# A change to a kernel

A Trainium2 kernel in raw Bass. Each change is traced through the code before it is run; then its result is given, and at the end why.

## The inputs

From the reference program:

~~~python
kernel_name = 'mk_gnn_preln_d1_gnn_r64_6adb9f'
_drawn_inputs = setup_inputs
def setup_inputs(seed: int=0):
    np.random.seed(seed)
    _w = jnp.asarray
    def _rec_inputs():
        import jax
        import jax.numpy as jnp
        _gk = jax.random.key(seed)
        x = -0.000202 + 1 * jax.random.normal(jax.random.fold_in(_gk, 1), (50000, 128), jnp.float32)
        src = jax.random.randint(jax.random.fold_in(_gk, 2), (12500,), 0, 50000, jnp.int32)
        dst = jax.random.randint(jax.random.fold_in(_gk, 3), (12500,), 0, 50000, jnp.int32)
        _o = jnp.argsort(dst, stable=True)
        src = src[_o]
        dst = dst[_o]
        return (x, src, dst)
    x, src, dst = _rec_inputs()
    def _L0_gnn_setup():
        import jax, jax.numpy as jnp
        import numpy as np
        N, E, D_IN, H, D_OUT = (50000, 25000, 128, 512, 128)
        def _gin_agg(x, edge_index):
            src, dst = (edge_index[0], edge_index[1])
            return x + jax.ops.segment_sum(x[src], dst, num_segments=N)
        key = jax.random.key(seed)
        ks = jax.random.split(key, 10)
        feature = jax.random.normal(ks[0], (N, D_IN), dtype=jnp.float32)
        edge_index = jax.random.randint(ks[1], (2, E), 0, N, dtype=jnp.int64)
        def lin(k, fan_in, fan_out):
            kw, kb = jax.random.split(k)
            bound = 1.0 / np.sqrt(fan_in)
            w = jax.random.uniform(kw, (fan_in, fan_out), jnp.float32, -bound, bound)
            b = jax.random.uniform(kb, (fan_out,), jnp.float32, -bound, bound)
            return (w, b)
        w1, b1 = lin(ks[2], D_IN, H)
        w2, b2 = lin(ks[3], H, H)
        w3, b3 = lin(ks[4], H, H)
        w4, b4 = lin(ks[5], H, D_OUT)
        return {'feature': feature, 'edge_index': edge_index, 'w1': w1, 'b1': b1, 'w2': w2, 'b2': b2, 'w3': w3, 'b3': b3, 'w4': w4, 'b4': b4}
    _L0_gnn_all = _L0_gnn_setup()
    _L0_gnn_in = {k: v for k, v in _L0_gnn_all.items() if k in ('w1', 'b1', 'w2', 'b2', 'w3', 'b3', 'w4', 'b4')}
    del _L0_gnn_all
    return {'x': x, 'src': src, 'dst': dst, 'L0_gnn_w1': _L0_gnn_in['w1'], 'L0_gnn_b1': _L0_gnn_in['b1'], 'L0_gnn_w2': _L0_gnn_in['w2'], 'L0_gnn_b2': _L0_gnn_in['b2'], 'L0_gnn_w3': _L0_gnn_in['w3'], 'L0_gnn_b3': _L0_gnn_in['b3'], 'L0_gnn_w4': _L0_gnn_in['w4'], 'L0_gnn_b4': _L0_gnn_in['b4']}
def setup_inputs(seed=0):
    import zlib
    import numpy as np
    out = dict(_drawn_inputs(seed))
    spreads = {}
    factors = {'L0_gnn_b1': 8.0, 'L0_gnn_b2': 7.789, 'L0_gnn_b3': 5.893}
    for name, (base, spread) in spreads.items():
        noise = np.random.default_rng([zlib.crc32(name.encode()), seed]).standard_normal(out[name].shape)
        drawn = base * np.exp(spread * noise) if base else spread * noise
        out[name] = jnp.asarray(drawn.astype(out[name].dtype))
    for name, factor in factors.items():
        out[name] = (out[name] * factor).astype(out[name].dtype)
    return out
~~~

## The kernel

This version passes the check below. Parts that the changes do not touch are left out, as marked.

~~~python
from contextlib import ExitStack
import concourse.bass as bass
from concourse import mybir
P = 128
ROWS = 512
SUB = ROWS // P
EPS = 1e-5
F32 = mybir.dt.float32
F32R = mybir.dt.float32r
I32 = mybir.dt.int32
ALU = mybir.AluOpType
ACT = mybir.ActivationFunctionType
def wait(engine, sem, value):
    if isinstance(value, int) and value <= 0:
        return
    engine.wait_ge(sem, value)
def gnn_kernel(nc, x, src, dst, w1, b1, w2, b2, w3, b3, w4, b4, out):
    N, D = x.shape
    E = src.shape[0]
    H = w1.shape[1]
    KC = H // P
    T = -(-N // ROWS)
    TE = -(-E // P)
    TE2 = TE + TE % 2
    TE4 = (TE + 2 + 3) // 4 * 4
    LAST_E = E - (TE - 1) * P
    TRASH = N
# ... lines 28 to 35 stand in the diff
    agg_table = nc.dram_tensor("agg_table", [SUM_ROWS, D], F32).ap()
    key_rows = nc.dram_tensor("key_rows", [TE4 * P], F32).ap()
    win_rows = nc.dram_tensor("win_rows", [TE4 * P], F32).ap()
    ctx = ExitStack()
    with ctx:
        def sb(name, shape, dt=F32):
            return ctx.enter_context(nc.sbuf_tensor(name, shape, dt))
        def sem(name):
            return ctx.enter_context(nc.semaphore(name))
        w_hi = {n: sb(f"w{n}_hi", [P, s], F32R) for n, s in ((1, H), (2, KC * H), (3, KC * H), (4, KC * D))}
        w_lo = {n: sb(f"w{n}_lo", [P, s], F32R) for n, s in ((1, H), (2, KC * H), (3, KC * H), (4, KC * D))}
        NB = 3 * KC + 1
        b_nat = sb("b_nat", [NB, P])
        b_cols = sb("b_cols", [P, NB])
        b1_col, b2_col, b3_col = (b_cols[:, k * KC:(k + 1) * KC] for k in range(3))
        b4_col = b_cols[:, 3 * KC:NB]
        b3_row = sb("b3_row", [P, H])
# ... lines 53 to 58 stand in the diff
        agg_in = sb("agg_in", [P, 2, SUB * D])
        h0 = sb("h0", [P, 2, SUB * D])
        hT_hi = sb("hT_hi", [P, 2, ROWS], F32R)
        hT_lo = sb("hT_lo", [P, 2, ROWS], F32R)
# ... lines 63 to 77 left out
        key_all = sb("key_all", [P, TE4])
        win_all = sb("win_all", [P, TE4])
        edge_no = sb("edge_no", [P, TE4])
        src_f = sb("src_f", [P, TE4])
        src_all = sb("src_all", [P, TE4], I32)
        dst_all = sb("dst_all", [P, TE4], I32)
        from_all = sb("from_all", [P, TE4], I32)
        rep_all = sb("rep_all", [P, TE4], I32)
        nat = sb("nat", [P, 6, P])
        nat_i = sb("nat_i", [P, 2, P], I32)
        bad = sb("bad", [P, 4])
# ... lines 89 to 94 stand in the diff
        from_f = sb("from_f", [P, TE4])
        trash = sb("trash", [P, 1])
        e_key = sb("e_key", [P, 2])
        e_cnt = sb("e_cnt", [P, 3])
        e_from = [sb(f"e_from{q}", [P, 1], I32) for q in range(4)]
        e_dst = [sb(f"e_dst{q}", [P, 1], I32) for q in range(4)]
        e_rep = [sb(f"e_rep{q}", [P, 1], I32) for q in range(4)]
        e_row = sb("e_row", [P, 4, P])
        e_eq = sb("e_eq", [P, 2, 3, P], F32R)
        e_junk = sb("e_junk", [P, P])
# ... lines 105 to 121 left out
        f_res = [h0[:, 0, q * D:(q + 1) * D] for q in range(2)]
        f_out = [x_res[:, 0, q * D:(q + 1) * D] for q in range(2)]
        c_tot = agg_in[:, 0, :]
        w_raw = {1: x_res[:, 0, :], 2: z_out[:, 0, :], 3: z_out[:, 1, :], 4: x_res[:, 1, :]}
# ... lines 126 to 141 stand in the diff
        e_summed, e_sum_ready = sem("e_summed"), sem("e_sum_ready")
        scattered = [sem(f"scattered{q}") for q in range(2)]
        x_loaded = [sem(f"x_loaded{q}") for q in range(2)]
# ... lines 145 to 157 left out
        waited = sem("waited")
# ... lines 159 to 172 left out
        def apart(engine):
            engine.sem_inc(waited, 1)
        def node_rows(table, n):
            base = N - ROWS if isinstance(n, int) and n == T - 1 else n * ROWS
            return table[bass.ds(base, ROWS), :].rearrange("(p j) f -> p (j f)", j=SUB)
        def filled(n, q):
            return 8 * (n - q) + 16
        def node_loop(engine, body):
            for i in range(FIRST, LOOP0):
                body(i, i % 2)
            with engine.Fori(LOOP0, LOOP1, 2) as i:
                body(i, LOOP0 % 2)
                body(i + 1, 1 - LOOP0 % 2)
            for i in range(LOOP1, T + 3):
# ... lines 187 to 204 stand in the diff
            if o_exists(o) and (not isinstance(o, int) or o >= E0):
                with engine.If(general_case < 1):
# ... lines 207 to 212 stand in the diff
            return not isinstance(e, int) or 0 <= e < TE4
        def filled4(n, r):
            return 4 * (n - r) + 16
        def quad_loop(engine, body):
# ... lines 217 to 224 left out
        def is_general(engine):
            engine.wait_ge(setup_done, 1)
            return engine.value_load(general_i[0:1, 0:1], min_val=0, max_val=1)
# ... lines 228 to 232 left out
        def tail_sync(sp):
            general_case = is_general(sp)
            with sp.If(general_case > 0):
                sp.dma_start(z_sums.rearrange("(p r) f -> p r f", p=P),
                             zeros[:, None, 0:H].broadcast_to([P, SUM_ROWS // P, H])).then_inc(c_zeroed, 16)
                def key_load(o):
                    sp.wait_ge(c_idx, o + 1)
                    sp.dma_start(e_row[:, 0, :], key_rows[None, bass.ds(o * P, P)].broadcast_to([P, P]))\
# ... lines 241 to 246 stand in the diff
                    wait(sp, t_eq, s - 3)
                    sp.dma_start(e_row[:, r, :], win_rows[None, bass.ds(s * P, P)].broadcast_to([P, P]))\
                      .then_inc(t_row[r], 16)
            quad_loop(sp, step)
        def tail_pool(pool):
            for n in (T - 2, T - 1):
                pool.wait_ge(out_stored[n % 2], filled(n, n % 2))
                pool.wait_ge(z_stored[n % 2], filled(n, n % 2))
            def step(s, r, summed):
# ... lines 256 to 283 left out
            general_case = is_general(pool)
            with pool.If(general_case > 0):
                def add(o):
# ... lines 287 to 303 left out
        def tail_act(act):
            general_case = is_general(act)
            with act.If(general_case > 0):
                def add(o):
# ... lines 308 to 312 left out
            def step(s, r):
                if t_exists(s):
                    act.wait_ge(t_g[r], filled4(s, r))
                    wait(act, t_sum_ps, s - 2)
                    act.activation(g_hi[r], g_in[r], ACT.Copy).then_inc(t_hi, 1)
                e, q = s - 2, r % 2
                if t_exists(e):
                    act.wait_ge(t_tr_ps, e + 1)
                    wait(act, t_o_ps, e - 1)
                    act.activation(f_hi[q], X[q][:, :], ACT.Relu).then_inc(t_a_hi, 1)
            quad_loop(act, step)
        def tail_dve(dve):
            general_case = is_general(dve)
            with dve.If(general_case > 0):
                def add(o):
# ... lines 328 to 383 left out
        def tail_pe(pe, product):
            general_case = is_general(pe)
            with pe.If(general_case > 0):
                def add(o):
# ... lines 388 to 392 left out
            def step(s, r):
                q = r % 2
                e = s - 2
                if t_exists(e):
                    pe.wait_ge(t_pre, e + 1)
                    wait(pe, t_a_lo, e - 1)
                    for c in range(KC):
                        last = pe.transpose(X[q][:, c * P:(c + 1) * P], f_pre[q][:, c * P:(c + 1) * P], ident[:, :])
                    last.then_inc(t_tr_ps, 1)
                e = s - 3
                if t_exists(e):
                    pe.wait_ge(t_a_lo, e + 1)
                    wait(pe, t_res, e - 1)
                    product(X[3 - q][:, 0:D], lambda a, k: (f_hi, f_lo)[a][1 - q][:, k * P:(k + 1) * P],
                            lambda b, k: (w_hi, w_lo)[b][4][:, k * D:(k + 1) * D], KC).then_inc(t_o_ps, 1)
                e = s - 1
                if t_exists(e):
                    pe.wait_ge(t_lo, s + 1 if t_exists(s) else TE4)
                    pe.wait_ge(t_eq, e + 1)
                    wait(pe, t_sum, e - 1)
                    blocks = [d for d in (-1, 0, 1) if t_exists(e + d)]
                    for d in blocks:
                        for m, part in enumerate((g_hi, g_lo)):
                            last = pe.matmul(Y[1 - q][:, :], e_eq[:, 1 - q, d + 1, :], part[(r + 3 + d) % 4],
                                             start=(d == blocks[0] and m == 0), stop=(d == blocks[-1] and m == 1))
                    last.then_inc(t_sum_ps, 1)
            quad_loop(pe, step)
        @block.sync
        def _(sp):
            sp.wait_ge(pool_const, 2)
            for k, table in enumerate((dst, src)):
                sp.dma_start(nat_i[0:TE - 1, k, :], table[0:(TE - 1) * P].rearrange("(t c) -> t c", c=P))\
# ... lines 425 to 451 stand in the diff
            def load_agg(n, q):
                wait(sp, hT_ps, n - 1)
                o = min(n + LAG, TE2 - 1) if isinstance(n, int) else n + LAG
                odd = o % 2 if isinstance(n, int) else q
                sp.wait_ge(scattered[odd], filled(o, odd))
                sp.dma_start(agg_in[:, q, :], node_rows(agg_table, n)).then_inc(agg_loaded[q], 16)
            def store_z(n, q):
                sp.wait_ge(z_copied, SUB * (n + 1))
                if isinstance(n, int) and n == T - 1:
                    sp.wait_ge(z_stored[1 - q], filled(T - 2, 1 - q))
                sp.dma_start(node_rows(z_table, n), z_out[:, q, :]).then_inc(z_stored[q], 16)
            def load_res(n, q):
                wait(sp, out_stored[q], filled(n, q) - 16)
                sp.dma_start(x_res[:, q, :], node_rows(x, n)).then_inc(res_loaded[q], 16)
            def store_out(n, q):
                sp.wait_ge(out_ready, n + 1)
                if isinstance(n, int) and n == T - 1:
                    sp.wait_ge(out_stored[1 - q], filled(T - 2, 1 - q))
                sp.dma_start(node_rows(out, n), x_res[:, q, :]).then_inc(out_stored[q], 16)
# ... lines 471 to 480 stand in the diff
                if exists(i + 3):
                    load_agg(i + 3, 1 - q)
                if exists(i - 3):
                    store_out(i - 3, 1 - q)
# ... lines 485 to 487 left out
        def _(pool):
            pool.iota(nat_i[0:TE4, 0, :], pattern=[[1, P]], base=N - (TE - 1) * P, channel_multiplier=P)\
                .then_inc(pool_const, 1)
            pool.memset(nat_i[0:TE4, 1, :], 0).then_inc(pool_const, 1)
# ... lines 492 to 512 stand in the diff
                wait(pool, e_nmr, o - 1)
# ... lines 514 to 530 stand in the diff
                pool.tensor_tensor(rstd[:, q, :], mv[:, q, :, 1], half_neg[:, 0:SUB], ALU.pow).then_inc(root_ready, 1)
            def node_add(n, q):
                pool.wait_ge(h0_ready, n + 1)
                pool.wait_ge(agg_loaded[q], filled(n, q))
                pool.tensor_tensor(agg_in[:, q, :], agg_in[:, q, :], h0[:, q, :], ALU.add).then_inc(h1_ready, 1)
            def low_h2(n, c, q):
# ... lines 537 to 543 stand in the diff
                if exists(i):
# ... lines 545 to 570 stand in the diff
                act.activation(e_h[:, q, :], e_x[:, q, :], ACT.Relu, bias=e_rstd[:, q, 1:2], scale=e_rstd[:, q, 0:1])\
                   .then_inc(e_h_ready, 1)
                act.wait_ge(e_h_ready, o + 1)
                wait(act, e_summed, o - 1)
                act.activation(e_h_hi[:, q, :], e_h[:, q, :], ACT.Copy).then_inc(e_hi_ready, 1)
            def edge_sum(o, q):
                act.wait_ge(e_summed, o + 1)
                wait(act, scattered[q], filled(o, q) - 16)
                act.activation(e_sum[:, q, :], HB[:, 0:D], ACT.Copy).then_inc(e_sum_ready, 1)
# ... lines 580 to 586 stand in the diff
                for j in (2 * half, 2 * half + 1):
                    last = act.activation(h0[:, q, j * D:(j + 1) * D], x_in[:, q, j * D:(j + 1) * D], ACT.Relu,
# ... lines 589 to 591 left out
            def upper_hT(n, q):
                act.wait_ge(hT_ps, n + 1)
                wait(act, l1_ps, KC * (n - 1))
                act.activation(hT_hi[:, q, :], HB[:, :], ACT.Copy).then_inc(hT_hi_ready, 1)
# ... lines 596 to 598 left out
            def upper_1(n, c, q):
                act.wait_ge(r1_ready, KC * n + c + 1)
                wait(act, l2_ps, KC * (n - 1))
                act.activation(a1_hi[:, q, c, :], L1B[:, :], ACT.Copy).then_inc(a1_hi_ready, 1)
# ... lines 603 to 624 left out
            def step(i, q):
# ... lines 626 to 656 left out
        def _(dve):
            chain = [0]
            def link(instruction):
# ... lines 660 to 728 stand in the diff
                dve.wait_ge(e_stat, 2 * o + 1)
                wait(dve, e_root, o - 1)
                apart(dve)
                dve.bn_aggr(e_mv[:, q, 0:2], e_bn[:, :]).then_inc(e_stat, 1)
                dve.wait_ge(e_stat, 2 * o + 2)
                dve.tensor_scalar(e_mv[:, q, 2:3], e_mv[:, q, 1:2], EPS, None, ALU.add).then_inc(e_var, 1)
            def edge_bias(o, q):
                dve.wait_ge(e_root, o + 1)
                wait(dve, e_h_ready, o - 1)
                dve.scalar_tensor_tensor(e_rstd[:, q, 1:2], e_mv[:, q, 0:1], -1.0, e_rstd[:, q, 0:1],
                                         ALU.mult, ALU.mult).then_inc(e_nmr, 1)
            def edge_low(o, q):
                dve.wait_ge(e_hi_ready, o + 1)
                wait(dve, e_summed, o - 1)
                dve.tensor_tensor(e_h_lo[:, q, :], e_h[:, q, :], e_h_hi[:, q, :].bitcast(F32), ALU.subtract)\
                   .then_inc(e_lo_ready, 1)
            def edge_norm(o, q):
# ... lines 746 to 752 stand in the diff
                    last = dve.bn_stats(bn[:, j, :], x_in[:, q, j * D:(j + 1) * D])
                last.then_inc(n_stat, 1)
# ... lines 755 to 762 left out
                dve.tensor_scalar(mv[:, q, :, 1], mv[:, q, :, 1], EPS, None, ALU.add).then_inc(var_ready, 1)
# ... lines 764 to 787 left out
            def copy_z(n, j, q):
                dve.wait_ge(z_ps, SUB * n + j + 1)
                wait(dve, zT_ps, KC * (n - 1))
                wait(dve, z_stored[q], filled(n, q) - 16)
# ... lines 792 to 796 left out
            def add_res(n, q):
                dve.wait_ge(o_ps, n + 1)
# ... lines 799 to 806 stand in the diff
                        low_1(i + 1, c, 1 - q)
                    if c == 0 and exists(i + 3):
# ... lines 809 to 834 left out
        def _(pe):
            PARTS = ((0, 0), (0, 1), (1, 0))
            def product(ps, left, right, ks):
                for k in range(ks):
                    for m, (a, b) in enumerate(PARTS):
                        last = pe.matmul(ps, left(a, k), right(b, k), start=(k == 0 and m == 0),
                                         stop=(k == ks - 1 and m == 2))
# ... lines 842 to 862 stand in the diff
                edge = min(n + E0, TE2 - 1) if isinstance(n, int) else n + E0
                pe.wait_ge(e_sum_ready, edge + 1)
                for j in range(SUB):
# ... lines 866 to 916 left out
            def step(i, q):
                if isinstance(i, int) and i == FIRST:
                    pe.wait_ge(w_low, 4)
                for c in range(KC):
                    if exists(i + 1):
                        layer1(i + 1, c, 1 - q)
                    if exists(i):
                        layer2(i, c, q)
                    if exists(i - 2):
                        transpose_z(i - 2, c, q)
                    if exists(i - 1):
                        layer3(i - 1, c, 1 - q)
                    if c == 0 and exists(i - 3):
                        layer4(i - 3, 3)
                    if c > 0 and exists(i - 2):
                        layer4(i - 2, c - 1)
                    if c == 1 and exists(i + 2):
                        transpose_in(i + 2, q)
                    if c == 2 and exists(i - 3):
                        transpose_out(i - 3, i + 3 if exists(i + 2) else T)
                    if c == 3:
                        newest = min(i, T + 2) - 3 if isinstance(i, int) else i - 3
                        edge_part(pe, general_case, edge_product(newest), i + E0 + 3, 1 - q)
# ... lines 940 to 957 left out
~~~

## The check

Each version is built for the chip and then run in the instruction-level simulator with its race detector on. The run must end, and the outputs must be finite and agree with the reference within bounds. A version can fail by a data race, a semaphore race, a deadlock, NaN or inf, wrong values, a read of memory that it has not written, or a refusal by the build. The simulator fills memory that was never written with NaN and refuses most reads of bytes that still belong to an earlier tile.

## Change 1, to the kernel above

~~~diff
--- before.py
+++ after.py
@@ -28,8 +28,13 @@
     SUM_ROWS = -(-(N + P) // P) * P
     E0, LAG = 4, 2
     FIRST, LOOP0 = -4, 4
-    LOOP1 = LOOP0 + (TE2 - (E0 + 4) - LOOP0) // 2 * 2
+    LEAD = 4
+    ZERO_FIRST = 2 * LEAD
+    ZERO_LATE = SUM_ROWS // ROWS - 2
+    AHEAD = ZERO_FIRST - FIRST
+    LOOP1 = LOOP0 + (ZERO_LATE - AHEAD - LOOP0) // 2 * 2
     assert D == P and H % P == 0 and SUB == KC == 4 and TE4 <= P and T >= 16 and TE4 >= 20
+    assert SUM_ROWS % ROWS == 0 and E0 <= LEAD and AHEAD >= E0 + 3 + LEAD and LOOP1 <= TE2 - (E0 + 4)
     assert LOOP0 + 2 <= LOOP1 <= T - 3 and TE2 + LAG <= T + E0 + 3 and (TE2 - E0) % 2 == 0
     z_table = nc.dram_tensor("z_table", [N, H], F32).ap()
     z_sums = nc.dram_tensor("z_sums", [SUM_ROWS, H], F32).ap()
@@ -53,6 +58,7 @@
         b4_row = sb("b4_row", [P, D])
         ident = sb("ident", [P, P])
         upper = sb("upper", [P, P])
+        shift_up = sb("shift_up", [P, P])
         ones = sb("ones", [P, P])
         zeros = sb("zeros", [P, ROWS])
         x_in = sb("x_in", [P, 2, SUB * D])
@@ -89,6 +95,8 @@
         general = sb("general", [P, 1])
         general_i = sb("general_i", [P, 1], I32)
         iota_nat = sb("iota_nat", [P, P], I32)
+        lane_nat = sb("lane_nat", [P, P], I32)
+        lane_col = sb("lane_col", [P, 1], I32)
         iota_col = sb("iota_col", [P, TE4], I32)
         half_neg = sb("half_neg", [P, SUB])
         dst_f = sb("dst_f", [P, TE4])
@@ -126,16 +134,22 @@
         banks = [ctx.enter_context(nc.psum_tensor(f"bank{i}", [P, 512], F32)) for i in range(8)]
         X, Y, HB, OB = banks[0:4], banks[4:6], banks[6], banks[7]
         L1B, ZTB, Z = banks[0], banks[1], banks[2:4]
-        edges_loaded, consts_loaded, w_loaded = sem("edges_loaded"), sem("consts_loaded"), sem("w_loaded")
+        edges_loaded, consts_loaded = sem("edges_loaded"), sem("consts_loaded")
+        w_loaded = {n: sem(f"w{n}_loaded") for n in range(1, 5)}
         biases_loaded, bias_tr, b_cols_ready = sem("biases_loaded"), sem("bias_tr"), sem("b_cols_ready")
         pool_const = sem("pool_const")
         w_split, w_low = sem("w_split"), sem("w_low")
         setup = sem("setup")
         edge_tr, rows_stored, shifted = sem("edge_tr"), sem("rows_stored"), sem("shifted")
+        rep_nat_ready, rep_tr, rep_ready = sem("rep_nat_ready"), sem("rep_tr"), sem("rep_ready")
+        p_row, p_link, p_done = sem("p_row"), sem("p_link"), sem("p_done")
         bad_ready, bad_sum = sem("bad_ready"), sem("bad_sum")
-        window_ready, setup_done, agg_zeroed = sem("window_ready"), sem("setup_done"), sem("agg_zeroed")
+        window_ready, setup_done = sem("window_ready"), sem("setup_done")
+        agg_zeroed, all_zeroed = sem("agg_zeroed"), sem("all_zeroed")
+        block_zeroed = [sem(f"block_zeroed{q}") for q in range(2)]
+        src_ready = sem("src_ready")
         row_loaded = [sem(f"row_loaded{q}") for q in range(2)]
-        e_idx, e_link, e_compared = sem("e_idx"), sem("e_link"), sem("e_compared")
+        e_compared = sem("e_compared")
         gathered = [sem(f"gathered{q}") for q in range(2)]
         e_stat, e_var, e_root, e_nmr = sem("e_stat"), sem("e_var"), sem("e_root"), sem("e_nmr")
         e_h_ready, e_hi_ready, e_lo_ready = sem("e_h_ready"), sem("e_hi_ready"), sem("e_lo_ready")
@@ -187,18 +201,20 @@
                 body(i, i % 2)
         def exists(n):
             return not isinstance(n, int) or 0 <= n < T
-        def edges_ahead(engine, first, rest):
-            for o in range(E0 + 1):
-                if o < E0:
-                    first(o, o % 2)
-                if o > 0:
-                    rest(o - 1, (o - 1) % 2)
+        def filled_zero(b):
+            return 8 * (b - ZERO_FIRST - b % 2) + 16
+        def edges_all(engine, first, rest, unrolled=False):
             general_case = is_general(engine)
             with engine.If(general_case > 0):
-                with engine.Fori(E0, TE2, 2) as o:
-                    for q in range(2):
-                        first(o + q, q)
-                        rest(o + q, q)
+                if unrolled:
+                    for o in range(E0, TE2):
+                        first(o, o % 2)
+                        rest(o, o % 2)
+                else:
+                    with engine.Fori(E0, TE2, 2) as o:
+                        for q in range(2):
+                            first(o + q, q)
+                            rest(o + q, q)
                 engine.wait_ge(e_sum_ready, TE2)
             return general_case
         def edge_part(engine, general_case, part, o, q):
@@ -207,6 +223,10 @@
                     part(o, q)
         def nothing(o, q):
             pass
+        def each_edge_tile(engine, body):
+            body(0)
+            with engine.Fori(1, TE2) as o:
+                body(o)
         def o_exists(o):
             return not isinstance(o, int) or 0 <= o < TE2
         def t_exists(e):
@@ -241,6 +261,8 @@
                       .then_inc(c_row, 16)
                 each_tile(sp, key_load)
                 sp.wait_ge(c_done, CHAIN_END)
+            sp.wait_ge(window_ready, 1)
+            sp.dma_start(win_rows.rearrange("(t c) -> t c", c=P), nat[0:TE4, 4, :]).then_inc(rows_stored, 16)
             sp.wait_ge(rows_stored, 32)
             def step(s, r):
                 if t_exists(s):
@@ -425,27 +447,39 @@
                   .then_inc(edges_loaded, 16)
                 sp.dma_start(nat_i[TE - 1:TE, k, 0:LAST_E], table[(TE - 1) * P:E].rearrange("(t c) -> t c", t=1))\
                   .then_inc(edges_loaded, 16)
-            sp.dma_start(w_raw[1], w1).then_inc(w_loaded, 16)
-            for n, table in ((2, w2), (3, w3), (4, w4)):
-                sp.dma_start(w_raw[n].rearrange("p (k n) -> p k n", k=KC), table.rearrange("(k p) n -> p k n", p=P))\
-                  .then_inc(w_loaded, 16)
-            sp.wait_ge(pool_const, 3)
-            sp.dma_start(agg_table.rearrange("(p r) f -> p r f", p=P),
-                         zeros[:, None, 0:D].broadcast_to([P, SUM_ROWS // P, D])).then_inc(agg_zeroed, 16)
-            sp.wait_ge(setup, 2)
+            sp.wait_ge(setup, 1)
             sp.dma_start(key_rows.rearrange("(t c) -> t c", c=P), nat[0:TE4, 0, :]).then_inc(rows_stored, 16)
+            for n in range(2):
+                sp.dma_start(x_in[:, n, :], node_rows(x, n)).then_inc(x_loaded[n], 16)
             sp.wait_ge(rows_stored, 16)
-            span = (TE4 - 2) * P
-            sp.dma_start(nat[0:TE4 - 2, 2, :], key_rows[1:1 + span].rearrange("(t c) -> t c", c=P)).then_inc(shifted, 16)
-            sp.dma_start(nat[0:TE4 - 2, 3, :], key_rows[P + 1:P + 1 + span].rearrange("(t c) -> t c", c=P))\
-              .then_inc(shifted, 16)
+            def row_load(o, slot):
+                return sp.dma_start(e_row[:, slot, :], key_rows[None, bass.ds(o * P, P)].broadcast_to([P, P]))
             def edge_load(o, q):
                 wait(sp, e_compared, o - 1)
-                sp.dma_start(e_row[:, q, :], key_rows[None, bass.ds(o * P, P)].broadcast_to([P, P]))\
-                  .then_inc(row_loaded[q], 16)
-            general_case = edges_ahead(sp, edge_load, nothing)
-            sp.wait_ge(window_ready, 1)
-            sp.dma_start(win_rows.rearrange("(t c) -> t c", c=P), nat[0:TE4, 4, :]).then_inc(rows_stored, 16)
+                row_load(o, q).then_inc(row_loaded[q], 16)
+            edge_load(0, 0)
+            edge_load(1, 1)
+            unsorted = is_general(sp)
+            with sp.If(unsorted > 0):
+                sp.wait_ge(pool_const, 3)
+                rows = (ZERO_LATE - ZERO_FIRST) * ROWS
+                sp.dma_start(agg_table[ZERO_FIRST * ROWS:ZERO_LATE * ROWS, :].rearrange("(p r) f -> p r f", p=P),
+                             zeros[:, None, 0:D].broadcast_to([P, rows // P, D])).then_inc(all_zeroed, 16)
+                def rep_load(o):
+                    wait(sp, p_done, o)
+                    row_load(o, 2).then_inc(p_row, 16)
+                each_edge_tile(sp, rep_load)
+            for o in range(2, E0):
+                edge_load(o, o % 2)
+            general_case = edges_all(sp, edge_load, nothing)
+            def zero_block(b, q):
+                wait(sp, block_zeroed[q], 8 * (b - ZERO_FIRST - q))
+                sp.dma_start(node_rows(agg_table, b), zeros[:, :]).then_inc(block_zeroed[q], 16)
+            def zero_and_load(o, q):
+                b = o - (E0 + 4) + AHEAD
+                if not isinstance(b, int) or b < ZERO_LATE:
+                    zero_block(b, q)
+                edge_load(o, q)
             def load_x(n, q):
                 wait(sp, h0_ready, n - 1)
                 sp.dma_start(x_in[:, q, :], node_rows(x, n)).then_inc(x_loaded[q], 16)
@@ -471,10 +505,10 @@
             def step(i, q):
                 if isinstance(i, int) and i == FIRST:
                     sp.wait_ge(w_low, 4)
-                edge_part(sp, general_case, edge_load, i + E0 + 4, q)
+                edge_part(sp, general_case, zero_and_load, i + E0 + 4, q)
                 if exists(i - 2):
                     store_z(i - 2, q)
-                if exists(i + 4):
+                if exists(i + 4) and not (isinstance(i, int) and i + 4 < 2):
                     load_x(i + 4, q)
                 if exists(i - 2):
                     load_res(i - 2, q)
@@ -492,21 +526,23 @@
             pool.memset(zeros[:, :], 0.0).then_inc(pool_const, 1)
             pool.memset(ones[:, :], 1.0).then_inc(pool_const, 1)
             pool.memset(ident[:, :], 0.0).then_inc(pool_const, 1)
-            pool.wait_ge(pool_const, 5)
+            pool.memset(shift_up[:, :], 0.0).then_inc(pool_const, 1)
+            pool.wait_ge(pool_const, 6)
             pool.affine_select(out=ident[:, :], in_=ident[:, :], compare_op=ALU.not_equal, fill=1.0, base=0,
+                               pattern=[[-1, P]], channel_multiplier=1).then_inc(pool_const, 1)
+            pool.affine_select(out=shift_up[:, :], in_=shift_up[:, :], compare_op=ALU.not_equal, fill=1.0, base=-1,
                                pattern=[[-1, P]], channel_multiplier=1).then_inc(pool_const, 1)
             pool.affine_select(out=upper[:, :], in_=ones[:, :], compare_op=ALU.is_gt, fill=0.0, base=0,
                                pattern=[[1, P]], channel_multiplier=-1).then_inc(pool_const, 1)
-            pool.iota(rep_all[:, :], pattern=[[0, TE4]], base=TRASH, channel_multiplier=1).then_inc(pool_const, 1)
+            pool.iota(lane_col[:, :], pattern=[[0, 1]], base=TRASH, channel_multiplier=1).then_inc(pool_const, 1)
+            pool.iota(lane_nat[0:TE4, :], pattern=[[1, P]], base=TRASH, channel_multiplier=0).then_inc(pool_const, 1)
             pool.iota(iota_nat[0:TE4, :], pattern=[[1, P]], base=0, channel_multiplier=P).then_inc(pool_const, 1)
             pool.iota(iota_col[:, :], pattern=[[P, TE4]], base=0, channel_multiplier=1).then_inc(pool_const, 1)
             pool.memset(half_neg[:, :], -0.5).then_inc(pool_const, 1)
             def gather(o, q):
-                pool.wait_ge(e_idx, o + 1)
                 wait(pool, e_h_ready, o - 1)
-                apart(pool)
                 pool.indirect_dma_start(e_x[:, q, :], None, x,
-                                        bass.IndirectOffsetOnAxis(ap=e_from[q][:, 0:1], axis=0))\
+                                        bass.IndirectOffsetOnAxis(ap=src_all[:, o:o + 1], axis=0))\
                     .then_inc(gathered[q], 16)
             def inverse_root(o, q):
                 pool.wait_ge(e_var, o + 1)
@@ -514,17 +550,39 @@
                 pool.tensor_tensor(e_rstd[:, q, 0:1], e_mv[:, q, 2:3], half_neg[:, 0:1], ALU.pow).then_inc(e_root, 1)
             def scatter(o, q):
                 pool.wait_ge(e_sum_ready, o + 1)
-                pool.wait_ge(e_link, 6 * o + 6)
-                if not isinstance(o, int) or o > 0:
+                if o > 0:
                     pool.wait_ge(scattered[1 - q], filled(o - 1, 1 - q))
                 apart(pool)
-                pool.indirect_dma_start(agg_table, bass.IndirectOffsetOnAxis(ap=e_rep[q][:, 0:1], axis=0),
+                pool.indirect_dma_start(agg_table, bass.IndirectOffsetOnAxis(ap=rep_all[:, o:o + 1], axis=0),
                                         e_sum[:, q, :], None, compute_op=ALU.add).then_inc(scattered[q], 16)
-            pool.wait_ge(agg_zeroed, 16)
-            def root_and_scatter(o, q):
+            def scatter_zeroed(o, q):
+                b = o + LEAD - 1
+                if ZERO_FIRST <= b < ZERO_LATE:
+                    pool.wait_ge(block_zeroed[b % 2], filled_zero(b))
+                scatter(o, q)
+            pool.wait_ge(src_ready, 1)
+            gather(0, 0)
+            gather(1, 1)
+            general_case = is_general(pool)
+            pool.wait_ge(rep_ready, 1)
+            pool.wait_ge(agg_zeroed, 32)
+            with pool.If(general_case > 0):
+                pool.wait_ge(p_done, TE2)
+                pool.wait_ge(all_zeroed, 16)
+            inverse_root(0, 0)
+            for o in range(1, E0 + 1):
+                if o < E0:
+                    inverse_root(o, o % 2)
+                scatter(o - 1, (o - 1) % 2)
+                if o < E0:
+                    gather(o + 1, (o + 1) % 2)
+            def rest_general(o, q):
                 inverse_root(o, q)
                 scatter(o, q)
-            general_case = edges_ahead(pool, gather, root_and_scatter)
+            def gather_general(o, q):
+                if o > E0:
+                    gather(o, q)
+            edges_all(pool, gather_general, rest_general, unrolled=True)
             def node_root(n, q):
                 pool.wait_ge(var_ready, n + 1)
                 wait(pool, nmr_ready, n - 1)
@@ -537,7 +595,7 @@
                 pool.wait_ge(h2_hi_ready, KC * n + c + 1)
                 pool.tensor_tensor(h2_lo[:, q, c, :], h2[:, c % 2, :], h2_hi[:, q, c, :].bitcast(F32), ALU.subtract)\
                     .then_inc(h2_lo_ready, 1)
-            def step(i, q):
+            def step(i, q, edges):
                 o = i + E0 + 3
                 if exists(i + 2):
                     node_add(i + 2, q)
@@ -545,26 +603,50 @@
                     low_h2(i, 0, q)
                 if exists(i + 3):
                     node_root(i + 3, 1 - q)
+                if edges and E0 <= o - 1 < TE2:
+                    scatter_zeroed(o - 1, q)
                 if exists(i):
                     low_h2(i, 1, q)
-                edge_part(pool, general_case, inverse_root, o, 1 - q)
+                if edges and E0 <= o < TE2:
+                    inverse_root(o, 1 - q)
                 if exists(i):
                     low_h2(i, 2, q)
                     low_h2(i, 3, q)
-                edge_part(pool, general_case, scatter, o, 1 - q)
-                edge_part(pool, general_case, gather, o + 1, q)
-            node_loop(pool, step)
+                if edges and E0 < o + 1 < TE2:
+                    gather(o + 1, q)
+            with pool.If(general_case > 0):
+                node_loop(pool, lambda i, q: step(i, q, False))
+            with pool.Else():
+                for i in range(FIRST, T + 3):
+                    step(i, i % 2, True)
             tail_pool(pool)
         @block.scalar
         def _(act):
+            def load_w(n, table):
+                if n == 1:
+                    act.dma_start(w_raw[n], table).then_inc(w_loaded[n], 16)
+                else:
+                    act.dma_start(w_raw[n].rearrange("p (k n) -> p k n", k=KC), table.rearrange("(k p) n -> p k n", p=P))\
+                       .then_inc(w_loaded[n], 16)
+            def split_w(n):
+                act.wait_ge(w_loaded[n], 16)
+                act.activation(w_hi[n][:, :], w_raw[n], ACT.Copy).then_inc(w_split, 1)
+            load_w(1, w1)
+            act.wait_ge(pool_const, 3)
+            act.dma_start(agg_table[0:ZERO_FIRST * ROWS, :].rearrange("(p r j) f -> p r (j f)", p=P, j=SUB),
+                          zeros[:, None, :].broadcast_to([P, ZERO_FIRST, ROWS])).then_inc(agg_zeroed, 16)
+            late = SUM_ROWS - ZERO_LATE * ROWS
+            act.dma_start(agg_table[ZERO_LATE * ROWS:SUM_ROWS, :].rearrange("(p r j) f -> p r (j f)", p=P, j=SUB),
+                          zeros[:, None, :].broadcast_to([P, late // ROWS, ROWS])).then_inc(agg_zeroed, 16)
+            load_w(2, w2)
             for at, table in ((0, b1), (KC, b2), (2 * KC, b3), (3 * KC, b4)):
                 rows = table.shape[0] // P
                 act.dma_start(b_nat[at:at + rows, :], table.rearrange("(c p) -> c p", p=P)).then_inc(biases_loaded, 16)
+            load_w(3, w3)
+            load_w(4, w4)
             act.dma_start(b3_row[:, :], b3[None, :].broadcast_to([P, H])).then_inc(consts_loaded, 16)
             act.dma_start(b4_row[:, :], b4[None, :].broadcast_to([P, D])).then_inc(consts_loaded, 16)
-            act.wait_ge(w_loaded, 64)
-            for n in range(1, 5):
-                act.activation(w_hi[n][:, :], w_raw[n], ACT.Copy).then_inc(w_split, 1)
+            split_w(1)
             def edge_h(o, q):
                 act.wait_ge(e_nmr, o + 1)
                 wait(act, e_lo_ready, o - 1)
@@ -580,7 +662,12 @@
             def h_and_sum(o, q):
                 edge_h(o, q)
                 edge_sum(o, q)
-            general_case = edges_ahead(act, nothing, h_and_sum)
+            for o in range(E0):
+                h_and_sum(o, o % 2)
+                if o % 2 == 1:
+                    split_w(2 + o // 2)
+            split_w(4)
+            general_case = edges_all(act, nothing, h_and_sum)
             def norm(n, q, half):
                 act.wait_ge(nmr_ready, n + 1)
                 wait(act, h1_ready, n - 1)
@@ -660,69 +747,78 @@
                 chain[0] += 1
                 instruction.then_inc(setup, 1)
                 dve.wait_ge(setup, chain[0])
+            dve.wait_ge(pool_const, 14)
+            link(dve.tensor_copy(nat[0:TE4, 5, :], lane_nat[0:TE4, :]))
+            link(dve.tensor_copy(trash[:, :], lane_col[:, :]))
             dve.wait_ge(edges_loaded, 64)
             link(dve.tensor_copy(nat[0:TE4, 0, :], nat_i[0:TE4, 0, :]))
             link(dve.tensor_copy(nat[0:TE4, 1, :], nat_i[0:TE4, 1, :]))
-            dve.wait_ge(pool_const, 11)
-            link(dve.tensor_copy(trash[:, :], rep_all[:, 0:1]))
+            link(dve.tensor_tensor(nat[0:TE4, 2, 1:P], nat[0:TE4, 0, 1:P], nat[0:TE4, 0, 0:P - 1], ALU.is_gt))
+            link(dve.tensor_tensor(nat[0:TE4, 2, 0:1], nat[0:TE4, 0, 0:1], nat[0:TE4, 0, 0:1], ALU.is_equal))
             dve.wait_ge(edge_tr, 2)
+            link(dve.tensor_copy(src_f[:, :], X[1][:, 0:TE4]))
+            dve.tensor_copy(src_all[:, :], src_f[:, :]).then_inc(src_ready, 1)
             link(dve.tensor_copy(key_all[:, :], X[0][:, 0:TE4]))
-            link(dve.tensor_copy(src_f[:, :], X[1][:, 0:TE4]))
-            link(dve.tensor_copy(src_all[:, :], src_f[:, :]))
-            dve.wait_ge(bias_tr, 1)
-            dve.tensor_copy(b_cols[:, :], X[3][:, 0:NB]).then_inc(b_cols_ready, 1)
-            for n in range(1, 5):
+            R = TE4 - 2
+            link(dve.tensor_tensor(nat[0:R, 4, 0:P - 1], nat[0:R, 0, 0:P - 1], nat[0:R, 0, 1:P], ALU.is_gt))
+            dve.wait_ge(edge_tr, 3)
+            link(dve.tensor_tensor(nat[0:R, 4, P - 1:P], nat[0:R, 0, P - 1:P], X[2][0:R, 0:1], ALU.is_gt))
+            link(dve.tensor_tensor(from_f[:, 0:R], key_all[:, 0:R], key_all[:, 1:R + 1], ALU.is_ge))
+            link(dve.reduce_sum(bad[:, 1:2], from_f[:, 0:R], axis=mybir.AxisListType.X))
+            link(dve.tensor_copy(bad[:, 2:3], iota_col[:, 0:1]))
+            link(dve.tensor_scalar(bad[:, 2:3], bad[:, 2:3], float(ROWS), float(-LAG * ROWS), ALU.mult, ALU.add))
+            link(dve.tensor_tensor(bad[0:R, 3:4], bad[0:R, 2:3], nat[0:R, 0, 0:1], ALU.is_gt))
+            link(dve.tensor_tensor(nat[0:R, 4, 0:1], nat[0:R, 4, 0:1], bad[0:R, 3:4], ALU.add))
+            link(dve.tensor_scalar(bad[:, 2:3], bad[:, 2:3], float((LEAD + LAG) * ROWS), None, ALU.add))
+            link(dve.tensor_tensor(bad[0:R, 3:4], nat[0:R, 0, P - 1:P], bad[0:R, 2:3], ALU.is_ge))
+            link(dve.tensor_tensor(nat[0:R, 4, 0:1], nat[0:R, 4, 0:1], bad[0:R, 3:4], ALU.add))
+            dve.reduce_sum(bad[0:R, 0:1], nat[0:R, 4, :], axis=mybir.AxisListType.X).then_inc(bad_ready, 1)
+            link(dve.tensor_tensor(nat[0:TE4, 3, :], nat[0:TE4, 0, :], nat[0:TE4, 5, :], ALU.subtract))
+            link(dve.tensor_tensor(nat[0:TE4, 3, :], nat[0:TE4, 3, :], nat[0:TE4, 2, :], ALU.mult))
+            dve.tensor_tensor(nat[0:TE4, 3, :], nat[0:TE4, 3, :], nat[0:TE4, 5, :], ALU.add).then_inc(rep_nat_ready, 1)
+            dve.wait_ge(bad_sum, 1)
+            link(dve.tensor_scalar(general[:, :], X[2][:, 1:2], 1.0, None, ALU.min))
+            dve.tensor_copy(general_i[:, :], general[:, :]).then_inc(setup_done, 1)
+            dve.wait_ge(rep_tr, 1)
+            dve.tensor_copy(rep_all[:, :], Y[0][:, 0:TE4]).then_inc(rep_ready, 1)
+            def window_tables():
+                link(dve.tensor_copy(nat[0:TE4, 5, :], iota_nat[0:TE4, :]))
+                link(dve.tensor_tensor(nat[0:TE4, 5, :], nat[0:TE4, 5, :], nat[0:TE4, 0, :], ALU.subtract))
+                dve.scalar_tensor_tensor(nat[0:TE4, 4, :], nat[0:TE4, 5, :], general[0:TE4, 0:1], nat[0:TE4, 0, :],
+                                         ALU.mult, ALU.add).then_inc(window_ready, 1)
+                link(dve.tensor_copy(win_all[:, :], iota_col[:, :]))
+                link(dve.tensor_tensor(win_all[:, :], win_all[:, :], key_all[:, :], ALU.subtract))
+                link(dve.scalar_tensor_tensor(win_all[:, :], win_all[:, :], general[:, 0:1], key_all[:, :],
+                                              ALU.mult, ALU.add))
+                link(dve.scalar_tensor_tensor(dst_f[:, :], key_all[:, :], float(N), key_all[:, :], ALU.is_lt, ALU.mult))
+                link(dve.tensor_copy(dst_all[:, :], dst_f[:, :]))
+                link(dve.tensor_tensor(from_f[:, :], dst_f[:, :], src_f[:, :], ALU.subtract))
+                link(dve.scalar_tensor_tensor(from_all[:, :], from_f[:, :], general[:, 0:1], src_f[:, :],
+                                              ALU.mult, ALU.add))
+            def low_w(n):
                 dve.wait_ge(w_split, n)
                 dve.tensor_tensor(w_lo[n][:, :], w_raw[n], w_hi[n][:, :].bitcast(F32), ALU.subtract)\
                    .then_inc(w_low, 1)
-            dve.wait_ge(shifted, 32)
-            R = TE4 - 2
-            link(dve.tensor_tensor(nat[0:R, 2, :], nat[0:R, 0, :], nat[0:R, 2, :], ALU.is_gt))
-            link(dve.tensor_tensor(nat[0:R, 3, :], nat[0:R, 0, :], nat[0:R, 3, :], ALU.is_ge))
-            link(dve.tensor_tensor(nat[0:R, 2, :], nat[0:R, 2, :], nat[0:R, 3, :], ALU.add))
-            link(dve.tensor_copy(bad[:, 2:3], iota_col[:, 0:1]))
-            link(dve.tensor_scalar(bad[:, 2:3], bad[:, 2:3], float(ROWS), float(-LAG * ROWS), ALU.mult, ALU.add))
-            link(dve.tensor_tensor(bad[0:R, 3:4], bad[0:R, 2:3], nat[0:R, 0, 0:1], ALU.is_gt))
-            link(dve.tensor_tensor(nat[0:R, 2, 0:1], nat[0:R, 2, 0:1], bad[0:R, 3:4], ALU.add))
-            dve.reduce_sum(bad[0:R, 0:1], nat[0:R, 2, :], axis=mybir.AxisListType.X).then_inc(bad_ready, 1)
-            dve.wait_ge(bad_sum, 1)
-            link(dve.tensor_scalar(general[:, :], X[2][:, 0:1], 1.0, None, ALU.min))
-            dve.tensor_copy(general_i[:, :], general[:, :]).then_inc(setup_done, 1)
-            link(dve.tensor_copy(nat[0:TE4, 5, :], iota_nat[0:TE4, :]))
-            link(dve.tensor_tensor(nat[0:TE4, 5, :], nat[0:TE4, 5, :], nat[0:TE4, 0, :], ALU.subtract))
-            link(dve.scalar_tensor_tensor(nat[0:TE4, 4, :], nat[0:TE4, 5, :], general[0:TE4, 0:1], nat[0:TE4, 0, :],
-                                          ALU.mult, ALU.add))
-            dve.tensor_copy(bad[:, 1:2], general[:, :]).then_inc(window_ready, 1)
-            link(dve.tensor_copy(win_all[:, :], iota_col[:, :]))
-            link(dve.tensor_tensor(win_all[:, :], win_all[:, :], key_all[:, :], ALU.subtract))
-            link(dve.scalar_tensor_tensor(win_all[:, :], win_all[:, :], general[:, 0:1], key_all[:, :],
-                                          ALU.mult, ALU.add))
-            link(dve.scalar_tensor_tensor(dst_f[:, :], key_all[:, :], float(N), key_all[:, :], ALU.is_lt, ALU.mult))
-            link(dve.tensor_copy(dst_all[:, :], dst_f[:, :]))
-            link(dve.tensor_tensor(from_f[:, :], dst_f[:, :], src_f[:, :], ALU.subtract))
-            link(dve.scalar_tensor_tensor(from_all[:, :], from_f[:, :], general[:, 0:1], src_f[:, :],
-                                          ALU.mult, ALU.add))
+            unsorted = is_general(dve)
+            with dve.If(unsorted > 0):
+                dve.wait_ge(rep_ready, 1)
+                def first_of_key(o):
+                    key = key_all[:, bass.ds(o, 1)]
+                    dve.wait_ge(p_row, 16 * (o + 1))
+                    dve.scalar_tensor_tensor(e_junk[:, :], e_row[:, 2, :], key, upper[:, :],
+                                             ALU.is_equal, ALU.mult, accum_out=e_cnt[:, 0:1]).then_inc(p_link, 1)
+                    dve.tensor_tensor(e_cnt[:, 1:2], trash[:, :], key, ALU.subtract).then_inc(p_link, 1)
+                    dve.wait_ge(p_link, 3 * o + 2)
+                    dve.scalar_tensor_tensor(e_cnt[:, 2:3], e_cnt[:, 0:1], 1.0, e_cnt[:, 1:2], ALU.min, ALU.mult)\
+                       .then_inc(p_link, 1)
+                    dve.wait_ge(p_link, 3 * o + 3)
+                    dve.tensor_tensor(rep_all[:, bass.ds(o, 1)], e_cnt[:, 2:3], key, ALU.add).then_inc(p_done, 1)
+                each_edge_tile(dve, first_of_key)
             def edge_index(o, q):
-                wait(dve, gathered[q], filled(o, q) - 16)
-                dve.tensor_copy(e_from[q][:, :], src_all[:, bass.ds(o, 1)]).then_inc(e_idx, 1)
-                dve.tensor_copy(e_key[:, q:q + 1], key_all[:, bass.ds(o, 1)]).then_inc(e_link, 1)
-                dve.wait_ge(e_link, 6 * o + 1)
                 dve.wait_ge(row_loaded[q], filled(o, q))
                 wait(dve, e_summed, o - 1)
-                dve.tensor_scalar(e_eq[:, q, 0, :], e_row[:, q, :], e_key[:, q:q + 1], None, ALU.is_equal)\
-                   .then_inc(e_link, 1)
-                dve.scalar_tensor_tensor(e_junk[:, :], e_row[:, q, :], e_key[:, q:q + 1], upper[:, :],
-                                         ALU.is_equal, ALU.mult, accum_out=e_cnt[:, 0:1]).then_inc(e_compared, 1)
-                dve.tensor_tensor(e_cnt[:, 1:2], trash[:, :], e_key[:, q:q + 1], ALU.subtract).then_inc(e_link, 1)
-                dve.wait_ge(e_link, 6 * o + 3)
-                dve.wait_ge(e_compared, o + 1)
-                dve.scalar_tensor_tensor(e_cnt[:, 2:3], e_cnt[:, 0:1], 1.0, e_cnt[:, 1:2], ALU.min, ALU.mult)\
-                   .then_inc(e_link, 1)
-                dve.wait_ge(e_link, 6 * o + 4)
-                wait(dve, scattered[q], filled(o, q) - 16)
-                dve.tensor_tensor(e_rep[q][:, :], e_cnt[:, 2:3], e_key[:, q:q + 1], ALU.add).then_inc(e_link, 1)
-                dve.wait_ge(e_link, 6 * o + 5)
-                dve.tensor_copy(rep_all[:, bass.ds(o, 1)], e_rep[q][:, :]).then_inc(e_link, 1)
+                dve.tensor_scalar(e_eq[:, q, 0, :], e_row[:, q, :], key_all[:, bass.ds(o, 1)], None, ALU.is_equal)\
+                   .then_inc(e_compared, 1)
             def edge_stats(o, q):
                 dve.wait_ge(gathered[q], filled(o, q))
                 dve.bn_stats(e_bn[:, :], e_x[:, q, :]).then_inc(e_stat, 1)
@@ -746,7 +842,17 @@
                 edge_stats(o, q)
                 edge_bias(o, q)
                 edge_low(o, q)
-            general_case = edges_ahead(dve, edge_index, edge_norm)
+            for o in range(E0 + 1):
+                if o < E0:
+                    edge_index(o, o % 2)
+                if o > 0:
+                    edge_norm(o - 1, (o - 1) % 2)
+                if o > 1:
+                    low_w(o - 1)
+            low_w(4)
+            dve.wait_ge(bias_tr, 1)
+            dve.tensor_copy(b_cols[:, :], X[3][:, 0:NB]).then_inc(b_cols_ready, 1)
+            general_case = edges_all(dve, edge_index, edge_norm)
             def norm(n, q):
                 dve.wait_ge(x_loaded[q], filled(n, q))
                 for j in range(SUB):
@@ -799,8 +905,9 @@
                 dve.wait_ge(res_loaded[q], filled(n, q))
                 dve.tensor_tensor(x_res[:, q, :], x_res[:, q, :], HB[:, :], ALU.add).then_inc(out_ready, 1)
             def step(i, q):
-                if isinstance(i, int) and i == FIRST:
+                if isinstance(i, int) and i == LOOP0 - 1:
                     dve.wait_ge(consts_loaded, 32)
+                    window_tables()
                 o = i + E0 + 3
                 for c in range(KC):
                     if exists(i + 1):
@@ -842,21 +949,28 @@
                 return last
             W = {n: (w_hi[n], w_lo[n]) for n in range(1, 5)}
             HT, A1, H2, A3 = (hT_hi, hT_lo), (a1_hi, a1_lo), (h2_hi, h2_lo), (a3_hi, a3_lo)
-            pe.wait_ge(pool_const, 6)
-            pe.wait_ge(setup, 2)
+            pe.wait_ge(pool_const, 8)
+            pe.wait_ge(setup, 4)
+            pe.transpose(X[1][:, 0:TE4], nat[0:TE4, 1, :], ident[0:TE4, 0:TE4]).then_inc(edge_tr, 1)
             pe.transpose(X[0][:, 0:TE4], nat[0:TE4, 0, :], ident[0:TE4, 0:TE4]).then_inc(edge_tr, 1)
-            pe.transpose(X[1][:, 0:TE4], nat[0:TE4, 1, :], ident[0:TE4, 0:TE4]).then_inc(edge_tr, 1)
-            pe.wait_ge(biases_loaded, 64)
-            pe.transpose(X[3][:, 0:NB], b_nat[:, :], ident[0:NB, 0:NB]).then_inc(bias_tr, 1)
+            pe.matmul(X[2][0:TE4, 0:1], shift_up[0:TE4, 0:TE4], nat[0:TE4, 0, 0:1], start=True, stop=True)\
+              .then_inc(edge_tr, 1)
             pe.wait_ge(bad_ready, 1)
-            pe.matmul(X[2][:, 0:1], ones[0:TE4 - 2, :], bad[0:TE4 - 2, 0:1], start=True, stop=True).then_inc(bad_sum, 1)
+            pe.matmul(X[2][:, 1:2], ones[0:TE4 - 2, :], bad[0:TE4 - 2, 0:1], start=True, stop=False)
+            pe.matmul(X[2][:, 1:2], ones[:, :], bad[:, 1:2], start=False, stop=True).then_inc(bad_sum, 1)
+            pe.wait_ge(rep_nat_ready, 1)
+            pe.transpose(Y[0][:, 0:TE4], nat[0:TE4, 3, :], ident[0:TE4, 0:TE4]).then_inc(rep_tr, 1)
             def edge_step(o, q):
                 pe.wait_ge(e_lo_ready, o + 1)
-                pe.wait_ge(e_link, 6 * o + 2)
+                pe.wait_ge(e_compared, o + 1)
                 wait(pe, e_sum_ready, o)
                 pe.matmul(HB[:, 0:D], e_eq[:, q, 0, :], e_h_hi[:, q, :], start=True, stop=False)
                 pe.matmul(HB[:, 0:D], e_eq[:, q, 0, :], e_h_lo[:, q, :], start=False, stop=True).then_inc(e_summed, 1)
-            general_case = edges_ahead(pe, nothing, edge_step)
+            for o in range(E0):
+                edge_step(o, o % 2)
+            pe.wait_ge(biases_loaded, 64)
+            pe.transpose(X[3][:, 0:NB], b_nat[:, :], ident[0:NB, 0:NB]).then_inc(bias_tr, 1)
+            general_case = edges_all(pe, nothing, edge_step)
             def transpose_in(n, q):
                 pe.wait_ge(h1_ready, n + 1)
                 wait(pe, out_ready, n - 5)
~~~

### Trace

1. Hunks, in order.
- Constants: `LEAD`, `ZERO_FIRST`, `ZERO_LATE`, `AHEAD`, a new `LOOP1`.
- Tensors: `shift_up`, `lane_nat`, `lane_col`.
- Semaphores: per-weight `w_loaded`, `rep_*`, `p_*`, `block_zeroed`, `all_zeroed`, `src_ready`; `e_idx` and `e_link` go.
- `edges_all` replaces `edges_ahead`; `each_edge_tile` is added.
- `tail_sync`: takes over the `win_rows` store.
- SP: weight loads leave, the setup wait becomes 1, early x loads, a general-case row stream, blockwise zeroing of `agg_table`.
- Pool: more constants, gathers from `src_all`, scatters through `rep_all`, unrolled node loop in an `Else`.
- ACT: weight loads, end zeroing, splits spread among edge tiles.
- DVE: the setup chain is reordered, `rep_all` is built from `nat`, window tables move later.
- PE: `shift_up` matmul into `X[2]`, a two-part bad sum, a transpose into `Y[0]`.

2. Constants. N=50000 and E=12500 give TE=98, TE2=98, TE4=100, LAST_E=84, T=98, SUM_ROWS=50176=98*512. ZERO_FIRST=8, ZERO_LATE=96, AHEAD=12, LOOP1=4+80=84. The asserts: 50176%512=0; 12>=11; 84<=90; 6<=84<=95; 100<=105; 94 is even. All hold.

3. Pool counts. The two `nat_i` fills give 2, `zeros` 3, `ones` 4, `ident` 5, `shift_up` 6, and `pool.wait_ge(pool_const, 6)` matches. Then the `ident` select is 7, `shift_up` 8, `upper` 9, `lane_col` 10, `lane_nat` 11, `iota_nat` 12, `iota_col` 13, `half_neg` 14. PE waits 8, DVE 14, and the zeroing from `zeros` waits 3. Each covers what it reads.

4. The DVE `setup` chain, where each `link` adds one and waits for it:
- 1: `nat[0:TE4, 5, :]` from `lane_nat`.
- 2: `trash` from `lane_col`.
- then `dve.wait_ge(edges_loaded, 64)`.
- 3: `nat[0:TE4, 0, :]` from `nat_i[0:TE4, 0, :]`.
- 4: `nat[0:TE4, 1, :]`.
PE waits `setup` 4 before transposing planes 1 and 0, which is exact.

5. SP has `sp.wait_ge(setup, 1)` and then stores `nat[0:TE4, 0, :]` to `key_rows`. Which write does value 1 cover? Only plane 5. Plane 0 is written by the instruction that raises `setup` to 3. In the earlier code the first two links were planes 0 and 1 and SP waited 2, so the store was covered. Could another wait on SP cover it? Ahead of this store SP has `pool_const` 2, the four edge loads, which it does not wait for, and this wait. None implies link 3.

6. Could the DVE be known to have finished anyway? Link 3 comes after link 1 and also waits for all 64 increments of `edges_loaded`. Nothing makes SP wait for that. The Trainium skill's overview says engines run in parallel and synchronise only through semaphores. The likely timing may let the DMA read after the copy, since a DMA has a long first-byte latency, but that is no ordering. If the edge loads arrive late, plane 0 is still unwritten memory when it is read. The pair DVE write of `nat[:,0,:]` and SP DMA read of the same 100 partitions x 512 bytes is unordered. This is a finding, present on every run since no semaphore links the two.

7. Flag computation. `X[2][0:R,0:1]` is read after `edge_tr` 3. The later `start=True` into column 1 clears bits in the bank but not data, and `bad_ready` follows that read. The second matmul with `start=False` adds over the same column. The `shift_up` select sets 1 where p - c - 1 = 0, so output row c is the key of row c+1, as wanted. Sound.

8. `rep_all`. Plane 2 is 1 at a key's first lane, and plane 3 becomes (key-lane)*first+lane, giving the key or N+c. `Y[0]` is copied after `rep_tr`; Pool waits `rep_ready` before scatter. `src_all` is guarded by `src_ready`. The indirect DMA offset columns therefore have written data.

9. Weights and progress. ACT `split_w(1)` precedes tile 0; `split_w(2)` follows tile 1 and `split_w(3)` and `split_w(4)` follow tile 3. DVE `low_w(1)` comes at o=2, `low_w(2)` at o=3, after `edge_norm(2)`, and `low_w(3)` after `edge_norm(3)`. ACT's tiles 0 to 3 need only `edge_norm` of those tiles, which precedes the respective `low_w`. No cycle appears.

10. Zeroing. Ordinary block b=o-8+12 starts at o=4 with b=8. `scatter_zeroed(4)` needs b=7, which is below 8 and covered by `agg_zeroed` 32. At o=5, b=8 gives `filled_zero`=16, the first increment on `block_zeroed[0]`. At b=95, 8*(95-8-1)+16=704, the 44th odd block, and 44*16=704. The last ones agree. The bad flag rejects tiles whose last key reaches (t+LEAD)*ROWS, so scatters stay in zeroed rows.

11. Weighing. The counts in the zero stream, the flag and the weights agree. The `key_rows` store at `setup` 1 is ordered by nothing against the link that raises it to 3. The race detector should meet it near the start. A run that reads the unwritten plane first would show as an uninitialised read, the less likely label. The forecast is a data race.

Verdict before the run: it fails with a data race (chance of passing: 4 in 100).

### Result

The version failed with a data race.

~~~text
RaceCondition: Single-core race (core 0)
WRITE(nat) without proper synchronization with prior op READ(nat) that updates rows_stored to 16, but this WRITE only waited on rows_stored >= 0. The prior op is SDMA packets on HWDGE queue of SP (qSPDynamicHW) engines 0,1,2,3,4,5,6,7,8,9 (#4 on engine 0).
Prior Instruction I-58 :  SP DMACopy wait:S[setup]>=1 out=[dt.float32@key_rows_set:[[128, 100], [1, 128]]] in=[dt.float32@nat_set:[[768, 100], [1, 128]]] queue=qSPDynamicHW mode=Copy oob_is_err=True cce_op=AluOpType.bypass single_packet=False ant_dge_precooked=True  update:S[rows_stored]+=16
Current Instruction I-8294 : DVE TensorCopy wait:S[edges_loaded]>=64 out=[dt.float32@nat_set:[[768, 100], [1, 128]]] in=[dt.int32@nat_i_set:[[256, 100], [1, 128]]]  update:S[setup]++1
~~~

## Trying a fix

Step 5 found this fault: I-58 is the `key_rows` store behind `setup` 1, and I-8294, behind `edges_loaded` 64, is the plane 0 copy that should precede it. The repair makes SP wait for that copy's increment, `setup` 3.

~~~diff
--- before.py
+++ after.py
@@ -448,5 +448,5 @@
                 sp.dma_start(nat_i[TE - 1:TE, k, 0:LAST_E], table[(TE - 1) * P:E].rearrange("(t c) -> t c", t=1))\
                   .then_inc(edges_loaded, 16)
-            sp.wait_ge(setup, 1)
+            sp.wait_ge(setup, 3)
             sp.dma_start(key_rows.rearrange("(t c) -> t c", c=P), nat[0:TE4, 0, :]).then_inc(rows_stored, 16)
             for n in range(2):
~~~

Value 3 is raised by the copy into plane 0, so the store now follows its data. No printed line writes that plane later. The copy needs only edge loads that SP has already issued and Pool's constants, so no cycle forms, and link 4 is ordered after link 3. The remaining risk is a second fault hidden so far, most likely in the rolling zeroing or the unrolled Pool loop; the printed counts there agree. Chance of passing: 80 in 100.

The patched version passed the check.

The run confirms that the wait for 3 clears the reported race and that no second fault shows in the simulator; the patched version was not run on a chip. The patch cures the fault: the store needs the finished plane. It also holds the early x loads, which stand behind the store on SP, until the edge loads have landed. By the printed code, moving the plane 0 link together with its wait for `edges_loaded` 64 to the head of the chain should also serve, with SP still waiting for 1; that was not run.

## Why change 1 failed

The deciding rule is in the Trainium skill's overview: engines run in parallel and synchronise only through semaphores. In the earlier kernel planes 0 and 1 were the first two links and SP waited for 2, which protected the same store. A chip could send unwritten keys to `key_rows`, from which `e_row` and then `e_eq` are formed; no chip run is shown.

The trace in hindsight. The forecast was right, and by the true cause. Step 6 guessed that "The likely timing may let the DMA read after the copy"; the message lists the read as the prior operation. Step 11 said that reading first "would show as an uninitialised read"; the read came first in this run and the report was a race. Step 9 is wrong that ACT's tiles 0 to 3 "need only `edge_norm` of those tiles": `edge_sum` also waits for PE through `e_summed` and, from tile 2 on, for Pool through `scattered[q]`. These waits close no cycle in the printed code. Steps 4 and 5, which decide the case, hold. The pass of the patched version, with only the wait changed, agrees in the simulator with the conclusions of steps 7 to 10. The general-case branches may not have been exercised by these inputs, so the pass says little about them.

To carry over. When links of a chain that shares one counting semaphore are added, moved or removed, or a wait value on it changes, recount for every other engine which links its wait value now covers, and check that they include every link that its next work depends on.
